# A change to a kernel

A Trainium2 kernel in raw Bass. Each change is traced through the code before it is run; then its result is given, and at the end why.

## The inputs

From the reference program:

~~~python
kernel_name = 'mk_xattn_ffn_d1_seqx_r8_1b0d84'
~~~

The reference program's inputs, by name, type and shape:

~~~text
x: float32 [64, 64, 256]
ctx_2048: float32 [64, 64, 256]
mask_BxSx4224_bf0: bool [64, 64, 528]
L0_xattn_wq: float32 [256, 256]
L0_xattn_wk: float32 [256, 256]
L0_xattn_wv: float32 [256, 256]
L0_xattn_wo: float32 [256, 256]
L0_ffn_router_weight: float32 [32, 256]
L0_ffn_w_gate: float32 [32, 256, 96]
L0_ffn_w_up: float32 [32, 256, 96]
L0_ffn_w_down: float32 [32, 96, 256]
L0_ffn_sw_gate: float32 [256, 512]
L0_ffn_sw_up: float32 [256, 512]
L0_ffn_sw_down: float32 [512, 256]
L0_ffn_sgate_w: float32 [256, 1]
~~~

## The kernel

This version passes the check below. Parts that the changes do not touch are left out, as marked.

~~~python
from contextlib import ExitStack
import numpy as np
import concourse.bass as bass
from concourse import mybir
ALU = mybir.AluOpType
ACT = mybir.ActivationFunctionType
AXIS = mybir.AxisListType
F32 = mybir.dt.float32
F32R = mybir.dt.float32r
BF16 = mybir.dt.bfloat16
F16 = mybir.dt.float16
I32 = mybir.dt.int32
U32 = mybir.dt.uint32
P = 128
D = 256
DC = D // P
SEQ = 64
EXPERTS = 32
# ... lines 19 to 24 stand in the diff
RING = 6
BLOCK_SCATTERS = 2 * TOP
def build_xattn_moe(nc, x, ctx, ctx_t, wq_t, wk_t, wv_t, wo_t, router_t, w_gate_up, w_down,
                    sw_gate_up, sw_down, sent, returned, out):
# ... lines 29 to 35 stand in the diff
    FB = FS // P
    EARLY = 3
# ... lines 38 to 49 stand in the diff
            return stack.enter_context(nc.sbuf_tensor(name, shape, dt))
        def sem(name):
# ... lines 52 to 61 left out
        hnt = sb("hnt", [P, DC, tokens])
        w_gu = sb("w_gu", [P, DC, EXPERTS, 2 * F])
# ... lines 64 to 68 left out
        arena = sb("arena", [P, 8192])
        w_dn = arena[0:F, 0:EXPERTS * D].rearrange("f (e d) -> f e d", e=EXPERTS)
# ... lines 71 to 86 left out
        arena2 = sb("arena2", [P, 4096])
        w_hi = [by_chunk(w_hi_all, n) for n in range(4)]
# ... lines 89 to 104 stand in the diff
        moments = sb("moments", [P, 2, 2])
        rstd = sb("rstd", [P, 2])
# ... lines 107 to 118 left out
        gate_den = sb("gate_den", [P, tiles])
# ... lines 120 to 127 left out
        before = sb("before", [P, P], F16)
        ones_h = sb("ones_h", [P, P], F16)
        onehot = sb("onehot", [P, 2, TOP, EXPERTS], F16)
        chosen = [sb(f"chosen{n}", [P, 2, EXPERTS], F16) for n in range(2)]
# ... lines 132 to 154 stand in the diff
        back = sb("back", [P, slot_tiles], I32)
        psum = [stack.enter_context(nc.psum_tensor(f"bank{i}", [P, 512], F32)) for i in range(8)]
        b_t, b_q, b_k, b_v, b_s, b_p, b_o, b_y = psum
# ... lines 158 to 165 stand in the diff
        gate_banks, up_banks, sum_banks = (b_q, b_s), (b_v, b_k), (b_y, b_o)
        S = {n: sem(n) for n in (
            "consts", "dve_consts", "no_rows", "shared_w", "expert_w", "down_w",
# ... lines 169 to 175 left out
            "onehot_ready", "chosen_ready", "taken_ready", "pos_psum", "pos_read", "slot_ready",
# ... lines 177 to 182 stand in the diff
        w_in = [sem(f"{w}_in") for w in ("wq", "wk", "wv", "wo", "router")]
# ... lines 184 to 186 left out
        rows_sent = [sem(f"rows_sent{u}") for u in range(RING)]
        tile_in = [sem(f"tile_in{u}") for u in range(RING)]
        down_sent = [sem(f"down_sent{u}") for u in range(DOWNS)]
        picked_in = [sem(f"picked_in{u}") for u in range(YR)]
        AMID, BEHIND = EARLY, EARLY + 1
        POOL_CONSTS = 17
        IDENT_MADE = 5
# ... lines 194 to 200 stand in the diff
        def there(b):
            return 0 <= b < blocks
# ... lines 203 to 210 stand in the diff
        assert len(TURNS) == groups - BEHIND and sum(map(sum, TURNS)) == tiles // 2
        def weighed_by(g, f):
            done = sum(map(sum, TURNS[:max(g - BEHIND, 0)]))
            return done + (sum(TURNS[g - BEHIND][:f + 1]) if g >= BEHIND else 0)
        block = stack.enter_context(nc.Block())
        @block.sync
        def _(sp):
            def load_x(b):
                u, n = b % 2, b // 2
                if n > 0:
                    sp.wait_ge(x_in[u], 16 * n)
                sp.dma_start(resid[:, 2 * b:2 * b + 2, :], x_v[:, 2 * b:2 * b + 2, :]) \
                    .then_inc(x_in[u], 16)
            def load_ctx_t(b):
                wait(sp, "scores_psum", b - 1)
                sp.dma_start(ctxt_sb[b % 2], ctx_t_v[:, :, 256 * b:256 * b + 256]) \
                    .then_inc(ctxt_in[b % 2], 16)
            def load_ctx(b):
                wait(sp, "o_psum", b - 1)
                sp.dma_start(ctx_sb[b % 2], ctx_v[:, 2 * b:2 * b + 2, :]).then_inc(ctx_in[b % 2], 16)
            load_x(0)
            for n in range(-2, blocks):
# ... lines 233 to 238 left out
                if n == 0:
                    sp.wait_ge(S["consts"], POOL_CONSTS)
                    sp.dma_start(sent_head, no_row.unsqueeze(1).broadcast_to([P, EXPERTS, ROW])) \
                        .then_inc(S["no_rows"], 16)
                if n in (3, 4):
                    c = n - 3
                    sp.dma_start(ws_gu[:, c, :], sw_gate_up[:, c, :]).then_inc(S["shared_w"], 16)
                if n == 5:
                    sp.dma_start(ws_d[:, :, :], sw_down).then_inc(S["shared_w"], 16)
                if n >= 0:
                    e = EXPERTS // blocks
                    sp.dma_start(w_gu[:, :, e * n:e * n + e, :], w_gate_up[:, :, e * n:e * n + e, :]) \
# ... lines 251 to 271 stand in the diff
            for i in range(tiles // 2):
                wait(sp, "pick_step", 2 * TOP * (i - YR + 1))
                sp.dma_start(picked[i % YR], returned_v[:, 2 * i:2 * i + 2, :, :]) \
                    .then_inc(picked_in[i % YR], 16)
            sp.wait_ge(S["pick_step"], TOP * tiles)
            for t in range(tiles - GT, tiles):
                sp.wait_ge(S["shared_added"], t + 1)
                sp.dma_start(out_v[:, t, :], tile_of(t)).then_inc(S["out_done"], 16)
            sp.wait_ge(S["out_done"], 16 * (groups - 1 + GT))
        @block.gpsimd
        def _(pool):
# ... lines 283 to 285 left out
            pool.memset(upto[:, :], 1.0).then_inc(c, 1)
# ... lines 287 to 309 left out
            pool.memset(ones_e[:, :], 1.0).then_inc(c, 1)
# ... lines 311 to 323 left out
            def number(b):
# ... lines 325 to 380 left out
        def _(act):
# ... lines 382 to 395 left out
            for n in range(-1, blocks + 2):
# ... lines 397 to 424 left out
                if there(n - 1):
                    wait(act, "y_psum", n - 1)
                    wait(act, "o_psum", n)
                    act.copy(ot_hi.rearrange("p c t -> p (c t)"), b_o[:, :]).then_inc(S["ot_ready"], 1)
                if there(n + 1):
                    wait(act, "k_psum", n + 2)
                    act.copy(kt.rearrange("p c t -> p (c t)"), b_k[:, :]).then_inc(S["kt_ready"], 1)
                if there(n - 2):
                    b = n - 2
                    wait(act, "hnt_psum", b + 1)
                    act.copy(hnt[:, :, 256 * b:256 * b + 256],
                             b_t[:, :].rearrange("p (c t) -> p c t", c=DC)).then_inc(S["hnt_ready"], 1)
# ... lines 437 to 442 left out
                if there(n - 2):
                    b = n - 2
                    wait(act, "logits_psum", b + 1)
                    act.copy(logits[:, 2 * b:2 * b + 2, :], logit_view).then_inc(S["logits_ready"], 1)
            shared_silu(0, 3)
            act.wait_ge(S["route_dve"], MARK["diffs"])
# ... lines 449 to 454 left out
            def expert_gt(pair):
                wait(act, "gu_psum", pair - 1)
                wait(act, "gt_psum", pair + 1)
                act.copy(gt[pair % 2].rearrange("p s c q -> p (s c q)"), gt_banks[pair % 2][:, :]) \
                    .then_inc(S["gt_ready"], 1)
            def expert_silu(pair):
                wait(act, "act_et_psum", pair - 1)
# ... lines 462 to 473 stand in the diff
                    act.activation(act_t[:, k // 2, :], b_s[:, :], ACT.Silu).then_inc(S["silu_ready"], 1)
            def store(g):
                act.wait_ge(S["pick_step"], TOP * GT * (g + 1))
                act.wait_ge(S["shared_added"], GT * (g + 1))
# ... lines 478 to 491 left out
        def _(pe):
# ... lines 493 to 499 left out
            def three_products(out_view, column, stationary, moving, late_sem=None, count=0):
                terms = [(0, 0), (0, 1), (1, 0)] if column else [(0, 0), (1, 0), (0, 1)]
                for n, (s_part, m_part) in enumerate(terms):
                    if n == 2 and late_sem is not None:
# ... lines 504 to 508 left out
            def shared_products(g, f, bank, first_column, done):
                at = first_column + P * f
# ... lines 511 to 545 left out
            for n in range(-1, blocks + 3):
# ... lines 547 to 557 left out
                if there(n):
# ... lines 559 to 564 left out
                    for j in range(2):
                        for c in range(DC):
                            for h in range(2):
                                at = P * j + SEQ * h
                                last = pe.matmul(scores[SEQ * h:SEQ * h + SEQ, j, :, SEQ * h:SEQ * h + SEQ],
                                                 qt[:, c, at:at + SEQ], keys_of[u][:, :, c, at:at + SEQ],
                                                 start=(c == 0), stop=(c == DC - 1),
                                                 tile_position=(0, SEQ * h))
                    last.then_inc(S["scores_psum"], 1)
                if there(n - 1):
# ... lines 575 to 577 left out
                    for j in range(2):
                        for s in range(2):
                            at = 256 * j + P * s
# ... lines 581 to 590 left out
                if there(n - 1):
# ... lines 592 to 596 left out
                    for c in range(DC):
                        for j in range(2):
                            at = 256 * c + P * j
# ... lines 600 to 637 left out
                if there(n - 2):
# ... lines 639 to 642 left out
                    for j in range(2):
                        at = 256 * b + P * j
# ... lines 645 to 648 left out
                if there(n - 3):
# ... lines 650 to 653 left out
                    wait(pe, "qt_ready", min(n + 2, blocks))
                    wait(pe, "silu_ready", n - blocks + 2 if (n - blocks) % 2 else n - blocks + 1)
# ... lines 656 to 660 left out
            wait(pe, "taken_ready", 2 * blocks)
# ... lines 662 to 664 left out
            for g in range(1, EARLY):
                for f in range(FB):
# ... lines 667 to 686 stand in the diff
                        at = 256 * s + P * c
                        last = pe.transpose(gt_banks[pair % 2][:, at:at + P],
                                            rows[:, u, s, P * c:P * c + P], ident[:, :])
# ... lines 690 to 697 stand in the diff
                return values
# ... lines 699 to 709 stand in the diff
                wait(pe, "act_et_ready", pair)
                for s in range(2):
                    last = pe.transpose(b_v[0:F, P * s:P * s + P],
                                        act_e[pair % 2][:, s, :], ident[:, :])
                last.then_inc(S["act_et_psum"], 1)
# ... lines 715 to 724 stand in the diff
                if t >= 0:
                    wait(pe, "shared_act", FB * g + FB)
                    wait(pe, "shared_added", GT * g + t)
                    for f in range(FB):
# ... lines 729 to 731 left out
                elif k % 2 == 0:
                    wait(pe, "shared_psum", g)
                    wait(pe, "silu_ready", FB * g + f)
                    wait(pe, "shared_act", FB * g + f)
                    shared_products(g, f, b_s, 0, "sg_psum")
                else:
                    wait(pe, "silu_ready", FB * g + f + 1)
# ... lines 739 to 743 left out
            pe.wait_ge(S["shared_added"], GT * EARLY)
            for pair in range(pairs):
# ... lines 746 to 751 left out
                if ahead:
# ... lines 753 to 763 stand in the diff
            shared_gate(BEHIND, 1)
            expert_down(pairs - 1, e[pairs - 1])
            shared_up(BEHIND, 0)
            pe.wait_ge(S["down_ready"], pairs - 1)
            shared_up(BEHIND, 1)
            pe.wait_ge(S["down_ready"], pairs)
# ... lines 770 to 774 left out
        def _(dve):
# ... lines 776 to 795 left out
            def shared_mul(g, f):
                wait(dve, "silu_ready", FB * g + f + 1)
                wait(dve, "su_psum", FB * g + f + 1)
# ... lines 799 to 808 left out
            for n in range(-2, blocks + 3):
# ... lines 810 to 910 left out
                if there(n - 3):
                    b = n - 3
                    wait(dve, "pos_read", b + 1)
                    with nc.allow_low_precision(reason="one whole number and zeros"):
                        dve.tensor_reduce(slot[:, 2 * b:2 * b + 2, :], slot_prod[:, :, :, :], AXIS.X,
                                          ALU.add).then_inc(S["slot_ready"], 1)
# ... lines 917 to 926 left out
            made = [0]
            def made_by(ins, mark=None):
                ins.then_inc(S["route_dve"], 1)
                made[0] += 1
                if mark is not None:
                    assert MARK[mark] == made[0], (mark, made[0])
                return made[0]
            def after(count):
                dve.wait_ge(S["route_dve"], count)
            made_by(dve.tensor_tensor(top_diff[:, :, :], top_val[:, :, 0:TOP],
                                      top_val[:, :, 0:1].broadcast_to([P, tiles, TOP]), ALU.subtract),
# ... lines 938 to 985 stand in the diff
            after(n)
            n = made_by(dve.reciprocal(shared_gate[:, :], gate_den[:, :]))
            made_by(dve.reciprocal(top_sum[:, :], top_sum[:, :]), "gate_den")
            after(made[0])
            made_by(dve.tensor_tensor(combine[:, :, :], combine[:, :, :],
                                      top_sum[:, :].unsqueeze(2).broadcast_to([P, tiles, TOP]),
                                      ALU.mult))
            shared_add(0)
            for g in range(1, EARLY):
                for f in range(2 if g == 1 else 0, FB):
# ... lines 996 to 1011 stand in the diff
                u = pair % DOWNS
                if pair >= DOWNS:
                    dve.wait_ge(down_sent[u], 32 * (pair // DOWNS))
                wait(dve, "down_psum", pair + 1)
                dve.tensor_copy(down_e[u].rearrange("p s d -> p (s d)"), down_banks[pair % 2][:, :]) \
                    .then_inc(S["down_ready"], 1)
            def back_of(half, step):
                u = 2 * half % RING
                first = 4 * half
# ... lines 1021 to 1027 stand in the diff
                                      .broadcast_to([P, 4, TOP]), ALU.is_equal) \
                        .then_inc(S["meant_ready"], 1)
                if step == 1:
                    wait(dve, "meant_ready", half + 1)
                    wait(dve, "back_ready", half)
                    dve.tensor_tensor(meant_no[:, :, :], meant[:, :, :], meta[:, :, TOP:2 * TOP],
                                      ALU.mult).then_inc(S["meant_no_ready"], 1)
                if step == 2:
                    wait(dve, "meant_no_ready", half + 1)
                    dve.tensor_reduce(back_to[:, :], meant_no[:, :, :], AXIS.X, ALU.add) \
                        .then_inc(S["back_to_ready"], 1)
                if step == 3:
                    wait(dve, "back_to_ready", half + 1)
                    dve.tensor_tensor(back[:, first:first + 4], back_to[:, :],
                                      slot_no[:, first:first + 4], ALU.max) \
                        .then_inc(S["back_ready"], 1)
            def unit_add(t):
                wait(dve, "unit_psum", t + 1)
# ... lines 1046 to 1057 stand in the diff
                    expert_act_copy(pair - 1)
# ... lines 1059 to 1064 stand in the diff
                    wait(dve, "silu_ready", FB * AMID + f + 1)
                    wait(dve, "su_psum", FB * AMID + f + 1)
                    dve.tensor_tensor(act_t[:, f, :], b_s[:, :], act_t[:, f, :], ALU.mult) \
# ... lines 1068 to 1075 stand in the diff
                wait(dve, "shared_added", GT * g)
                dve.wait_ge(picked_in[i % YR], 16 * (i // YR + 1))
                for k in range(TOP):
                    for j in range(2):
                        t = 2 * i + j
                        tile = tile_of(t)
                        if k > 0:
                            wait(dve, "pick_step", 2 * TOP * i + 2 * (k - 1) + j + 1)
# ... lines 1084 to 1087 left out
            for g in range(BEHIND, groups):
# ... lines 1089 to 1093 left out
                wait(dve, "pick_step", 2 * TOP * weighed)
                shared_add(g)
_OUT = ((64, 64, 256), "float32")
def kernel(x, ctx_2048, mask_BxSx4224_bf0, L0_xattn_wq, L0_xattn_wk, L0_xattn_wv, L0_xattn_wo,
# ... lines 1098 to 1106 left out
    experts, _, f = L0_ffn_w_gate.shape
# ... lines 1108 to 1124 left out
    nc = bacc.Bacc("TRN2", target_bir_lowering=False, num_devices=1)
# ... lines 1126 to 1132 stand in the diff
    r = run_bass_kernel_spmd(nc, [arrays], core_ids=[0])
    return r.results[0]["out"].reshape(_OUT[0])
~~~

## The check

Each version is built for the chip and then run in the instruction-level simulator with its race detector on. The run must end, and the outputs must be finite and agree with the reference within bounds. A version can fail by a data race, a semaphore race, a deadlock, NaN or inf, wrong values, a read of memory that it has not written, or a refusal by the build. The simulator fills memory that was never written with NaN and refuses most reads of bytes that still belong to an earlier tile.

## Change 1, to the kernel above

~~~diff
--- before.py
+++ after.py
@@ -19,6 +19,7 @@
 TOP = 4
 F = 96
 FS = 512
+QUARTER = 32
 EPS = 1e-5
 SCALE = 1.0 / 16.0
 ROW = D + 2 * TOP
@@ -29,7 +30,10 @@
     tokens = x.shape[0]
     tiles = tokens // P
     blocks = tiles // 2
-    slot_tiles = tokens * TOP // P + EXPERTS
+    slot_tiles = (tokens * TOP + QUARTER * EXPERTS) // P
+    whole_tiles = (tokens * TOP - (P - QUARTER) * EXPERTS) // P
+    mixed_tiles = slot_tiles - whole_tiles
+    columns = whole_tiles + 4 * mixed_tiles
     pairs = slot_tiles // 2
     groups = tokens // 512
     GT = 4
@@ -38,12 +42,15 @@
     SENT_A_STEP = 7
     DOWNS = 4
     YR = 4
+    FIRST_MIXED = 3
+    LEAD = 2 * FIRST_MIXED
     assert blocks >= RING and pairs % 4 == 0 and tokens * TOP == tiles * P * TOP
+    assert whole_tiles == LEAD + 3 * mixed_tiles + 2 and EARLY * 512 >= 4 * 2 * DC * F
     x_v = x.rearrange("(t p) d -> p t d", p=P)
     ctx_v = ctx.rearrange("(t p) d -> p t d", p=P)
     ctx_t_v = ctx_t.rearrange("(c p) t -> p c t", p=P)
     out_v = out.rearrange("(t p) d -> p t d", p=P)
-    sent_head = sent.rearrange("(e r) w -> r e w", r=tokens)[0:P]
+    sent_head = sent[0:EXPERTS * tokens].rearrange("(e r) w -> r e w", r=tokens)[0:P]
     returned_v = returned[P * slot_tiles:P * slot_tiles + tokens * TOP].rearrange("(t p k) d -> p t k d", p=P, k=TOP)
     with ExitStack() as stack:
         def sb(name, shape, dt=F32):
@@ -89,16 +96,20 @@
         w_lo = [by_chunk(w_lo_all, n) for n in range(4)]
         gt = [arena2[:, 512 * n:512 * n + 512].rearrange("p (s c q) -> p s c q", s=2, c=DC)
               for n in range(2)]
+        gu_copy = hnt[:, 0, 0:4 * DC * 2 * F].rearrange("p (q c f) -> p q c f", q=4, c=DC)
+        dn_copy = hnt[0:F, 1, 0:4 * D].rearrange("f (q d) -> f q d", q=4)
         down_e = [arena2[:, 1024 + 512 * n:1536 + 512 * n].rearrange("p (s d) -> p s d", s=2)
                   for n in range(DOWNS)]
         act_e = [arena2[:, 3072 + 192 * n:3264 + 192 * n].rearrange("p (s f) -> p s f", s=2)
                  for n in range(2)]
         tile_owner = arena2[:, 3712:3712 + slot_tiles]
-        tile_at = arena2[0:EXPERTS, 1024:1024 + slot_tiles]
-        tile_here = arena2[0:EXPERTS, 1024 + slot_tiles:1024 + 2 * slot_tiles]
-        tile_from = arena2[0:EXPERTS, 1536:1536 + slot_tiles]
-        tile_new = arena2[0:EXPERTS, 1536 + slot_tiles:1536 + 2 * slot_tiles]
-        tile_named = arena2[:, 2048:2048 + slot_tiles]
+        tile_at, tile_here, tile_from, tile_new, tile_no, mixed_at, mixed_here, mixed_new = (
+            arena2[0:EXPERTS, 1024 + columns * n:1024 + columns * n + columns] for n in range(8))
+        tile_named = arena2[:, 1024:1024 + columns]
+        row_of = arena2[:, 1024 + columns:1024 + 2 * columns].bitcast(I32)
+        expert_of = arena2[:, 1024 + 2 * columns:1024 + 3 * columns].bitcast(I32)
+        tile_row = arena[F:P, 0:columns].bitcast(I32)
+        tile_expert = arena[F:P, columns:2 * columns].bitcast(I32)
         rows = sb("rows", [P, RING, 2, ROW])
         no_row = rows[:, RING - 1, 0, :]
         stats = sb("stats", [P, 2, 6])
@@ -132,23 +143,23 @@
         taken = [sb(f"taken{n}", [P, 2, EXPERTS], F16) for n in range(2)]
         slot_prod = sb("slot_prod", [P, 2, TOP, EXPERTS])
         act_et = [arena2[0:F, 3456:3712].rearrange("p (s q) -> p s q", s=2),
-                  slot_prod[0:F, :, :, :].rearrange("p j k e -> p (j k e)").rearrange("p (s q) -> p s q", s=2)]
+                  slot_prod[0:F, :, :, :].rearrange("p j k e -> p (j k e)").rearrange("p (s q) -> p s q", s=2),
+                  hnt[0:F, 1, 4 * D:5 * D].rearrange("p (s q) -> p s q", s=2)]
         slot = sb("slot", [P, tiles, TOP], I32)
         upto = sb("upto", [EXPERTS, EXPERTS])
         ones_e = sb("ones_e", [EXPERTS, P])
         region = sb("region", [EXPERTS, 1])
         lane = sb("lane", [EXPERTS, 1])
         lanes_after = sb("lanes_after", [P, 1])
+        lanes_mixed = sb("lanes_mixed", [P, 1])
         slot_no = sb("slot_no", [P, slot_tiles])
         count_ci = sb("count_ci", [EXPERTS, 1], I32)
-        padded_ci = sb("padded_ci", [EXPERTS, 1], I32)
-        padded_c = sb("padded_c", [EXPERTS, 1])
-        last_c = sb("last_c", [EXPERTS, 1])
-        ends_c = sb("ends_c", [EXPERTS, 1])
-        starts_c = sb("starts_c", [EXPERTS, 1])
-        shift_c = sb("shift_c", [EXPERTS, 1])
-        tile_row = sb("tile_row", [P, slot_tiles], I32)
-        tile_expert = sb("tile_expert", [P, slot_tiles], I32)
+        padded_ci = sb("padded_ci", [EXPERTS, 2], I32)
+        padded_c = sb("padded_c", [EXPERTS, 2])
+        last_c = sb("last_c", [EXPERTS, 2])
+        ends_c = sb("ends_c", [EXPERTS, 2])
+        starts_c = sb("starts_c", [EXPERTS, 2])
+        shift_c = sb("shift_c", [EXPERTS, 2])
         meant = sb("meant", [P, 4, TOP])
         meant_no = sb("meant_no", [P, 4, TOP])
         back_to = sb("back_to", [P, 4])
@@ -158,8 +169,9 @@
         logit_view = b_p[:, 0:2 * (EXPERTS + 1)].rearrange("p (j e) -> p j e", j=2)
         pos_view = b_q[:, 0:2 * EXPERTS].rearrange("p (j e) -> p j e", j=2)
         count_view = b_p[0:EXPERTS, 400:401]
-        ends_view = b_p[0:EXPERTS, 404:405]
-        from_view, new_view = b_p[:, 0:slot_tiles], b_p[:, slot_tiles:2 * slot_tiles]
+        ends_view = b_p[0:EXPERTS, 404:406]
+        total_view = b_p[0:EXPERTS, 408:409]
+        from_view, new_view = b_p[:, 0:columns], b_p[:, columns:2 * columns]
         gt_banks = (b_t, b_p)
         gu_views = [bank[:, 0:4 * F].rearrange("p (s f) -> p s f", s=2) for bank in (b_q, b_o)]
         down_banks = (b_k, b_y)
@@ -177,6 +189,7 @@
             "count_psum", "ends_psum", "table_psum", "route_dve", "route_act", "tables_ready",
             "gt_psum", "gt_ready", "gu_psum", "gate_e_ready", "act_e_ready",
             "act_et_psum", "act_et_ready", "down_psum", "down_ready",
+            "gu_copied", "dn_copied_act", "dn_copied_dve",
             "meant_ready", "meant_no_ready", "back_to_ready", "back_ready",
             "sg_psum", "su_psum", "silu_ready", "shared_act", "shared_psum", "unit_psum", "shared_added",
             "pick_step", "out_done")}
@@ -194,7 +207,7 @@
         WARMING = 24
         WARMING_ON = 3
         DVE_CONSTS = 2
-        MARK = {"diffs": 1, "padded": 5, "from": 14, "gate_den": 18}
+        MARK = {"diffs": 1, "padded": 8, "from": 31, "gate_den": 35}
         def wait(eng, name, count):
             if count > 0:
                 eng.wait_ge(S[name], count)
@@ -203,8 +216,18 @@
         def tile_of(t):
             return resid[:, t, :]
         def unit_after(pair):
-            k = (pair - 4) // 6
-            return k if (pair - 4) % 6 == 0 and 0 <= k < 2 * FB + GT else None
+            k = (pair - 4) // 5
+            return k if (pair - 4) % 5 == 0 and 0 <= k < 2 * FB + GT else None
+        def mixed(pair):
+            return (pair - FIRST_MIXED) % 2 == 0 and 0 <= (pair - FIRST_MIXED) // 2 < mixed_tiles
+        def mixed_until(pair):
+            return min(max((pair - FIRST_MIXED) // 2 + 1, 0), mixed_tiles)
+        def column_of(pair):
+            return 2 * pair + 3 * mixed_until(pair - 1)
+        def tile_loads(pair):
+            return sum(5 if mixed(p) else 2 for p in range(pair % RING, pair + 1, RING))
+        def quarter(q):
+            return slice(QUARTER * q, QUARTER * q + QUARTER)
         def sums_until(g):
             return g - (1 if g > AMID else 0)
         TURNS = ((0, 1, 0, 3), (1, 1, 0, 3), (1, 1, 0, 2), (1, 1, 1, 0))
@@ -251,21 +274,23 @@
                         .then_inc(S["expert_w"], 16)
             sp.wait_ge(S["y_psum"], blocks)
             sp.dma_start(w_dn, w_down).then_inc(S["down_w"], 16)
-            sp.wait_ge(S["tables_ready"], 1)
+            sp.wait_ge(S["tables_ready"], 5)
             for u in range(RING):
                 sp.wait_ge(rows_sent[u], 16 * BLOCK_SCATTERS * len(range(u, blocks, RING)))
             for pair in range(pairs):
                 u = pair % RING
+                first, size = column_of(pair), QUARTER if mixed(pair) else P
                 _, at = nc.values_load_multi_w_load_instructions(
-                    tile_row[0:1, 2 * pair:2 * pair + 2], engines=[mybir.EngineType.SP],
-                    min_val=0, max_val=EXPERTS * tokens - P,
+                    tile_row[0:1, first:first + (5 if mixed(pair) else 2)], engines=[mybir.EngineType.SP],
+                    min_val=0, max_val=EXPERTS * tokens - size,
                     skip_runtime_bounds_check_because="a tile's first row is a row of an expert's "
                                                       "region, at most its count less a tile on")
                 wait(sp, "gt_psum", pair - RING + 1)
                 wait(sp, "back_ready", (pair - RING) // 2 + 1)
-                for s in range(2):
-                    sp.dma_start(rows[:, u, s, :], sent[bass.ds(at[s], P), :]) \
+                for q in range(P // size):
+                    sp.dma_start(rows[size * q:size * q + size, u, 0, :], sent[bass.ds(at[q], size), :]) \
                         .then_inc(tile_in[u], 16)
+                sp.dma_start(rows[:, u, 1, :], sent[bass.ds(at[P // size], P), :]).then_inc(tile_in[u], 16)
             sp.wait_ge(S["down_psum"], pairs)
             for u in range(DOWNS):
                 sp.wait_ge(down_sent[u], 32 * (pairs // DOWNS))
@@ -462,12 +487,47 @@
                 wait(act, "gu_psum", pair + 1)
                 act.activation(act_e[pair % 2], gu_views[pair % 2][:, :, 0:F], ACT.Silu) \
                     .then_inc(S["gate_e_ready"], 1)
+            copied_e = {}
+            def experts_to_copy(pair):
+                first = column_of(pair)
+                more = 7 if mixed(pair + 2) else 0
+                _, values = nc.values_load_multi_w_load_instructions(
+                    tile_expert[0:1, first:first + 4 + more], engines=[mybir.EngineType.Activation],
+                    min_val=0, max_val=EXPERTS - 1,
+                    skip_runtime_bounds_check_because="a tile's first row over the rows of a region "
+                                                      "is the number of an expert")
+                copied_e[pair], copied_e[pair + 2] = values[0:4], values[7:11]
+            def copy_gate_up(pair):
+                if pair == FIRST_MIXED:
+                    act.wait_ge(S["su_psum"], FB * EARLY)
+                    act.wait_ge(S["expert_w"], 16 * blocks)
+                wait(act, "gu_psum", pair - 1 if pair > FIRST_MIXED else 0)
+                for q in range(4):
+                    last = act.copy(gu_copy[:, q, :, :],
+                                    w_gu[:, :, bass.ds(copied_e[pair][q], 1), :]
+                                    .rearrange("p c e f -> p c (e f)"))
+                last.then_inc(S["gu_copied"], 1)
+            def copy_down(pair):
+                if pair == FIRST_MIXED:
+                    act.wait_ge(S["down_w"], 16)
+                wait(act, "down_psum", pair - 1 if pair > FIRST_MIXED else 0)
+                for q in (2, 3):
+                    last = act.copy(dn_copy[:, q, :], w_dn[:, bass.ds(copied_e[pair][q], 1), :]
+                                    .rearrange("f e d -> f (e d)"))
+                last.then_inc(S["dn_copied_act"], 1)
+            act.wait_ge(S["tables_ready"], 9)
             expert_gt(0)
             expert_gt(1)
             for pair in range(pairs):
                 expert_silu(pair)
                 if pair + 2 < pairs:
                     expert_gt(pair + 2)
+                if mixed(pair + 3) and (pair + 3 - FIRST_MIXED) % 4 == 0:
+                    experts_to_copy(pair + 3)
+                if mixed(pair + 2):
+                    copy_gate_up(pair + 2)
+                if mixed(pair - 2):
+                    copy_down(pair - 2)
                 k = unit_after(pair - 1)
                 if k is not None and k < 2 * FB and k % 2 == 0:
                     wait(act, "sg_psum", FB * AMID + k // 2 + 1)
@@ -667,20 +727,21 @@
                     shared_gate_up(g, f)
                     if g == 1 and f == 0:
                         pe.wait_ge(S["route_dve"], MARK["padded"])
-                        pe.matmul(ends_view, upto[:, :], padded_c[:, :], start=True, stop=True) \
-                            .then_inc(S["ends_psum"], 1)
+                        pe.matmul(ends_view, upto[:, :], padded_c[:, :], start=True, stop=True)
+                        pe.matmul(total_view, ones_e[:, 0:EXPERTS], padded_c[:, 0:1],
+                                  start=True, stop=True).then_inc(S["ends_psum"], 1)
                     if g == 1 and f == 1:
                         pe.wait_ge(S["route_dve"], MARK["from"])
                         pe.matmul(from_view, ones_e[:, :], tile_from, start=True, stop=True)
                         pe.matmul(new_view, ones_e[:, :], tile_new, start=True, stop=True) \
                             .then_inc(S["table_psum"], 1)
                 shared_down(g)
-            pe.wait_ge(S["tables_ready"], 4)
+            pe.wait_ge(S["tables_ready"], 10)
             pe.wait_ge(S["expert_w"], 16 * blocks)
             pe.wait_ge(S["down_w"], 16)
             def expert_transpose(pair, halves=(0, 1)):
                 u = pair % RING
-                pe.wait_ge(tile_in[u], 32 * (pair // RING + 1))
+                pe.wait_ge(tile_in[u], 16 * tile_loads(pair))
                 wait(pe, "gt_ready", pair - 1)
                 for s in halves:
                     for c in range(DC):
@@ -690,8 +751,9 @@
                 if 1 in halves:
                     last.then_inc(S["gt_psum"], 1)
             def experts_of(pair):
+                first = column_of(pair) + (4 if mixed(pair) else 0)
                 _, values = nc.values_load_multi_w_load_instructions(
-                    tile_expert[0:1, 2 * pair:2 * pair + 2], engines=[mybir.EngineType.PE],
+                    tile_expert[0:1, first:first + (1 if mixed(pair) else 2)], engines=[mybir.EngineType.PE],
                     min_val=0, max_val=EXPERTS - 1,
                     skip_runtime_bounds_check_because="a tile's first row over the rows of a region "
                                                       "is the number of an expert")
@@ -699,11 +761,21 @@
             def expert_up(pair, e):
                 wait(pe, "gt_ready", pair + 1)
                 wait(pe, "act_e_ready", pair - 1)
-                for s in range(2):
+                view, rows_t = gu_views[pair % 2], gt[pair % 2]
+                for s in (1, 0):
+                    if s == 0 and mixed(pair):
+                        wait(pe, "gu_copied", mixed_until(pair))
                     for c in range(DC):
-                        last = pe.matmul(gu_views[pair % 2][:, s, :], gt[pair % 2][:, s, c, :],
-                                         w_gu[:, c, bass.ds(e[s], 1), :].rearrange("p e f -> p (e f)"),
-                                         start=(c == 0), stop=(c == DC - 1))
+                        if s == 0 and mixed(pair):
+                            for q in range(4):
+                                last = pe.matmul(view[quarter(q), 0, :], rows_t[:, 0, c, quarter(q)],
+                                                 gu_copy[:, q, c, :], start=(c == 0), stop=(c == DC - 1),
+                                                 tile_position=(0, QUARTER * q))
+                        else:
+                            last = pe.matmul(view[:, s, :], rows_t[:, s, c, :],
+                                             w_gu[:, c, bass.ds(e[s - 2 + len(e)], 1), :]
+                                             .rearrange("p e f -> p (e f)"),
+                                             start=(c == 0), stop=(c == DC - 1))
                 last.then_inc(S["gu_psum"], 1)
             def expert_act_transpose(pair):
                 wait(pe, "act_e_ready", pair + 1)
@@ -715,10 +787,19 @@
             def expert_down(pair, e):
                 wait(pe, "down_ready", pair - 1)
                 wait(pe, "act_et_ready", pair + 1)
+                bank, act = down_banks[pair % 2], act_et[pair % 3]
+                if mixed(pair):
+                    wait(pe, "dn_copied_act", mixed_until(pair))
+                    wait(pe, "dn_copied_dve", mixed_until(pair))
                 for s in range(2):
-                    last = pe.matmul(down_banks[pair % 2][:, 256 * s:256 * s + 256], act_et[pair % 2][:, s, :],
-                                     w_dn[:, bass.ds(e[s], 1), :].rearrange("p e d -> p (e d)"),
-                                     start=True, stop=True)
+                    if s == 0 and mixed(pair):
+                        for q in range(4):
+                            pe.matmul(bank[quarter(q), 0:D], act[:, 0, quarter(q)], dn_copy[:, q, :],
+                                      start=True, stop=True, tile_position=(0, QUARTER * q))
+                    else:
+                        last = pe.matmul(bank[:, D * s:D * s + D], act[:, s, :],
+                                         w_dn[:, bass.ds(e[s - 2 + len(e)], 1), :].rearrange("p e d -> p (e d)"),
+                                         start=True, stop=True)
                 last.then_inc(S["down_psum"], 1)
             def shared_unit(k):
                 g, f, t = AMID, k // 2, k - 2 * FB
@@ -753,11 +834,12 @@
                     expert_transpose(pair + 2, halves=(1,))
                 if pair + 1 < pairs:
                     expert_up(pair + 1, e[pair + 1])
-                if pair > 1:
-                    expert_down(pair - 2, e[pair - 2])
+                if pair > 2:
+                    expert_down(pair - 3, e[pair - 3])
                 if unit_after(pair) is not None:
                     shared_unit(unit_after(pair))
             expert_act_transpose(pairs - 1)
+            expert_down(pairs - 3, e[pairs - 3])
             pe.wait_ge(S["shared_added"], GT * BEHIND)
             shared_gate(BEHIND, 0)
             expert_down(pairs - 2, e[pairs - 2])
@@ -938,48 +1020,110 @@
                     "diffs")
             shared_mul(0, 3)
             dve.wait_ge(S["count_psum"], 1)
-            n = made_by(dve.tensor_scalar(count_ci[:, :], count_view, region[:, :], float(P - 1),
+            n = made_by(dve.tensor_scalar(count_ci[:, :], count_view, region[:, :], float(QUARTER - 1),
                                           ALU.subtract, ALU.add))
             after(n)
-            n = made_by(dve.tensor_scalar(padded_ci[:, :], count_ci[:, :], 7, 7, ALU.logical_shift_right,
+            made_by(dve.tensor_scalar(padded_ci[:, 0:1], count_ci[:, :], 7, 7, ALU.logical_shift_right,
+                                      ALU.logical_shift_left))
+            n = made_by(dve.tensor_scalar(padded_ci[:, 1:2], count_ci[:, :], 5, 5, ALU.logical_shift_right,
                                           ALU.logical_shift_left))
             after(n)
-            made_by(dve.tensor_scalar(last_c[:, :], count_view, float(P), region[:, :], ALU.subtract,
+            made_by(dve.tensor_scalar(last_c[:, 0:1], count_view, float(P), region[:, :], ALU.subtract,
                                       ALU.max))
-            made_by(dve.tensor_copy(padded_c[:, :], padded_ci[:, :]), "padded")
+            made_by(dve.tensor_scalar(last_c[:, 1:2], count_view, float(QUARTER), region[:, :],
+                                      ALU.subtract, ALU.max))
+            made_by(dve.tensor_copy(padded_c[:, 0:1], padded_ci[:, 0:1]))
+            made_by(dve.tensor_tensor(padded_c[:, 1:2], padded_ci[:, 1:2], padded_ci[:, 0:1],
+                                      ALU.subtract), "padded")
+            wide, narrow = slice(0, whole_tiles), slice(whole_tiles, columns)
+            made_by(dve.tensor_scalar(tile_no[:, wide], slot_no[0:EXPERTS, 0:whole_tiles], lane[:, :],
+                                      float(P * whole_tiles), ALU.subtract, ALU.subtract))
+            made_by(dve.tensor_scalar(tile_no[:, narrow], slot_no[0:EXPERTS, 0:4 * mixed_tiles], lane[:, :],
+                                      QUARTER / P, ALU.subtract, ALU.mult))
             dve.wait_ge(S["ends_psum"], 1)
-            n = made_by(dve.tensor_tensor(ends_c[:, :], ends_view, lane[:, :], ALU.add))
+            made_by(dve.tensor_scalar(ends_c[:, :], ends_view, float(P * whole_tiles), None, ALU.subtract))
+            after(made[0])
+            n = made_by(dve.tensor_tensor(ends_c[:, 1:2], ends_c[:, 1:2], total_view, ALU.add))
             after(n)
             n = made_by(dve.tensor_tensor(starts_c[:, :], ends_c[:, :], padded_c[:, :], ALU.subtract))
             after(n)
-            made_by(dve.tensor_tensor(shift_c[:, :], starts_c[:, :], region[:, :], ALU.subtract))
-            tile_no = slot_no[0:EXPERTS, :]
-            n = made_by(dve.tensor_scalar(tile_here, tile_no, starts_c[:, :], None, ALU.is_ge))
+            n = made_by(dve.tensor_scalar(shift_c[:, :], starts_c[:, :], region[:, :], None, ALU.subtract))
             after(n)
-            n = made_by(dve.tensor_scalar(tile_at, tile_no, shift_c[:, :], last_c[:, :],
-                                          ALU.subtract, ALU.min))
-            n = made_by(dve.scalar_tensor_tensor(tile_here, tile_no, ends_c[:, :], tile_here,
-                                                 ALU.is_lt, ALU.mult))
+            made_by(dve.tensor_tensor(shift_c[:, 1:2], shift_c[:, 1:2], padded_c[:, 0:1], ALU.subtract))
+            made_by(dve.tensor_scalar(tile_here, tile_no, starts_c[:, 0:1], None, ALU.is_ge))
+            n = made_by(dve.tensor_scalar(mixed_here[:, narrow], tile_no[:, narrow], starts_c[:, 1:2], None,
+                                          ALU.is_ge))
+            after(n)
+            made_by(dve.tensor_scalar(tile_at[:, wide], tile_no[:, wide], shift_c[:, 0:1], last_c[:, 0:1],
+                                      ALU.subtract, ALU.min))
+            made_by(dve.tensor_scalar(tile_at[:, narrow], tile_no[:, narrow], shift_c[:, 0:1], last_c[:, 1:2],
+                                      ALU.subtract, ALU.min))
+            made_by(dve.tensor_scalar(mixed_at[:, narrow], tile_no[:, narrow], shift_c[:, 1:2], last_c[:, 1:2],
+                                      ALU.subtract, ALU.min))
+            made_by(dve.scalar_tensor_tensor(tile_here, tile_no, ends_c[:, 0:1], tile_here,
+                                             ALU.is_lt, ALU.mult))
+            n = made_by(dve.scalar_tensor_tensor(mixed_here[:, narrow], tile_no[:, narrow], ends_c[:, 1:2],
+                                                 mixed_here[:, narrow], ALU.is_lt, ALU.mult))
             after(n)
             made_by(dve.tensor_tensor(tile_from, tile_at, tile_here, ALU.mult))
-            n = made_by(dve.scalar_tensor_tensor(tile_new, tile_at, shift_c[:, :], tile_no,
-                                                 ALU.add, ALU.subtract))
+            made_by(dve.scalar_tensor_tensor(tile_new, tile_at, shift_c[:, 0:1], tile_no,
+                                             ALU.add, ALU.subtract))
+            n = made_by(dve.scalar_tensor_tensor(mixed_new[:, narrow], mixed_at[:, narrow], shift_c[:, 1:2],
+                                                 tile_no[:, narrow], ALU.add, ALU.subtract))
             after(n)
-            made_by(dve.scalar_tensor_tensor(tile_new, tile_new, float(P), tile_here, ALU.add, ALU.mult),
+            made_by(dve.tensor_tensor(mixed_at[:, narrow], mixed_at[:, narrow], mixed_here[:, narrow], ALU.mult))
+            made_by(dve.scalar_tensor_tensor(tile_new[:, wide], tile_new[:, wide], float(P),
+                                             tile_here[:, wide], ALU.add, ALU.mult))
+            made_by(dve.scalar_tensor_tensor(tile_new[:, narrow], tile_new[:, narrow], float(QUARTER),
+                                             tile_here[:, narrow], ALU.add, ALU.mult))
+            n = made_by(dve.scalar_tensor_tensor(mixed_new[:, narrow], mixed_new[:, narrow], float(QUARTER),
+                                                 mixed_here[:, narrow], ALU.add, ALU.mult))
+            after(n)
+            made_by(dve.tensor_tensor(tile_from[:, narrow], tile_from[:, narrow], mixed_at[:, narrow], ALU.add))
+            made_by(dve.tensor_tensor(tile_new[:, narrow], tile_new[:, narrow], mixed_new[:, narrow], ALU.add),
                     "from")
             shared_mul(1, 0)
             shared_mul(1, 1)
             dve.wait_ge(S["table_psum"], 1)
-            dve.tensor_copy(tile_row[:, :], from_view).then_inc(S["tables_ready"], 1)
-            dve.wait_ge(S["tables_ready"], 1)
-            dve.tensor_scalar(tile_expert[:, :], tile_row[:, :], tokens.bit_length() - 1, None,
+            def in_place(table, lo, hi):
+                return table[:, lo:hi].rearrange("p (g s) -> p g s", g=mixed_tiles)
+            middle = slice(LEAD, LEAD + 3 * mixed_tiles)
+            turns = in_place(tile_row, LEAD, columns - 2)
+            dve.tensor_copy(row_of, from_view).then_inc(S["tables_ready"], 1)
+            dve.tensor_copy(tile_row[:, 0:LEAD], from_view[F:P, 0:LEAD]).then_inc(S["tables_ready"], 1)
+            dve.tensor_copy(turns[:, :, 0:4], in_place(from_view[F:P, :], whole_tiles, columns)) \
+                .then_inc(S["tables_ready"], 1)
+            dve.tensor_copy(turns[:, :, 4:7], in_place(from_view[F:P, :], middle.start, middle.stop)) \
+                .then_inc(S["tables_ready"], 1)
+            dve.tensor_copy(tile_row[:, columns - 2:columns], from_view[F:P, middle.stop:whole_tiles]) \
+                .then_inc(S["tables_ready"], 1)
+            for q in range(4):
+                last = dve.tensor_scalar(lanes_mixed[quarter(q), :], lanes_after[quarter(q), :],
+                                         float(QUARTER * q - F), None, ALU.add)
+            last.then_inc(S["tables_ready"], 1)
+            dve.wait_ge(S["tables_ready"], 5)
+            dve.tensor_scalar(expert_of, row_of, tokens.bit_length() - 1, None,
                               ALU.logical_shift_right).then_inc(S["tables_ready"], 1)
-            dve.wait_ge(S["tables_ready"], 2)
-            dve.tensor_scalar(tile_named, tile_expert[:, :], 1.0, None, ALU.add) \
+            dve.tensor_scalar(tile_expert, tile_row, tokens.bit_length() - 1, None,
+                              ALU.logical_shift_right).then_inc(S["tables_ready"], 1)
+            dve.wait_ge(S["tables_ready"], 7)
+            dve.tensor_scalar(tile_named, expert_of, 1.0, None, ALU.add) \
                 .then_inc(S["tables_ready"], 1)
-            dve.wait_ge(S["tables_ready"], 3)
-            dve.scalar_tensor_tensor(tile_owner, new_view, lanes_after[:, :], tile_named,
-                                     ALU.is_gt, ALU.mult).then_inc(S["tables_ready"], 1)
+            dve.wait_ge(S["tables_ready"], 9)
+            def owned(place, news, lanes, names):
+                return dve.scalar_tensor_tensor(place, news, lanes, names, ALU.is_gt, ALU.mult)
+            places = in_place(tile_owner, LEAD, slot_tiles - 2)
+            owned(tile_owner[:, 0:LEAD], new_view[:, 0:LEAD], lanes_after[:, :], tile_named[:, 0:LEAD])
+            owned(places[:, :, 1:4], in_place(new_view, middle.start, middle.stop), lanes_after[:, :],
+                  in_place(tile_named, middle.start, middle.stop))
+            owned(tile_owner[:, slot_tiles - 2:slot_tiles], new_view[:, middle.stop:whole_tiles],
+                  lanes_after[:, :], tile_named[:, middle.stop:whole_tiles])
+            for q in range(4):
+                last = owned(places[quarter(q), :, 0],
+                             in_place(new_view[quarter(q), :], whole_tiles, columns)[:, :, q],
+                             lanes_mixed[quarter(q), :],
+                             in_place(tile_named[quarter(q), :], whole_tiles, columns)[:, :, q])
+            last.then_inc(S["tables_ready"], 1)
             dve.wait_ge(S["route_act"], 2)
             made_by(dve.tensor_reduce(top_sum[:, :], combine[:, :, :], AXIS.X, ALU.add))
             n = made_by(dve.tensor_scalar(gate_den[:, :], gate_den[:, :], 1.0, None, ALU.add))
@@ -996,16 +1140,16 @@
                     shared_mul(g, f)
                 if g + 1 < EARLY:
                     shared_add(g)
-            dve.wait_ge(S["tables_ready"], 4)
+            dve.wait_ge(S["tables_ready"], 10)
             shared_add(EARLY - 1)
             def expert_act(pair):
                 wait(dve, "gate_e_ready", pair + 1)
                 dve.tensor_tensor(act_e[pair % 2], gu_views[pair % 2][:, :, F:2 * F], act_e[pair % 2],
                                   ALU.mult).then_inc(S["act_e_ready"], 1)
             def expert_act_copy(pair):
-                wait(dve, "down_psum", pair - 1)
+                wait(dve, "down_psum", pair - 2)
                 wait(dve, "act_et_psum", pair + 1)
-                dve.tensor_copy(act_et[pair % 2].rearrange("p s q -> p (s q)"),
+                dve.tensor_copy(act_et[pair % 3].rearrange("p s q -> p (s q)"),
                                 b_v[0:F, 0:2 * P]) \
                     .then_inc(S["act_et_ready"], 1)
             def expert_down_copy(pair):
@@ -1021,7 +1165,7 @@
                 meta = rows[:, u:u + 2, :, D:ROW].rearrange("p u s w -> p (u s) w")
                 if step == 0:
                     for v in range(2):
-                        dve.wait_ge(tile_in[u + v], 32 * ((2 * half + v) // RING + 1))
+                        dve.wait_ge(tile_in[u + v], 16 * tile_loads(2 * half + v))
                     wait(dve, "meant_no_ready", half)
                     dve.tensor_tensor(meant[:, :, :], meta[:, :, 0:TOP],
                                       tile_owner[:, first:first + 4].unsqueeze(2)
@@ -1046,12 +1190,30 @@
                 tile = tile_of(GT * AMID + t)
                 dve.scalar_tensor_tensor(tile, b_s[:, 0:256], shared_gate[:, GT * AMID + t:GT * AMID + t + 1],
                                          tile, ALU.mult, ALU.add).then_inc(S["shared_added"], 1)
+            copied_e = {}
+            def experts_to_copy(pair):
+                first = column_of(pair)
+                more = 7 if mixed(pair + 2) else 0
+                _, values = nc.values_load_multi_w_load_instructions(
+                    tile_expert[0:1, first:first + 2 + more], engines=[mybir.EngineType.DVE],
+                    min_val=0, max_val=EXPERTS - 1,
+                    skip_runtime_bounds_check_because="a tile's first row over the rows of a region "
+                                                      "is the number of an expert")
+                copied_e[pair], copied_e[pair + 2] = values[0:2], values[7:9]
+            def copy_down(pair):
+                if pair == FIRST_MIXED:
+                    dve.wait_ge(S["down_w"], 16)
+                wait(dve, "down_psum", pair - 1 if pair > FIRST_MIXED else 0)
+                for q in (0, 1):
+                    last = dve.tensor_copy(dn_copy[:, q, :], w_dn[:, bass.ds(copied_e[pair][q], 1), :]
+                                           .rearrange("f e d -> f (e d)"))
+                last.then_inc(S["dn_copied_dve"], 1)
             for pair in range(pairs):
                 expert_act(pair)
                 if pair % 2 == 0:
                     back_of(pair // 2, 0)
-                if pair > 2:
-                    expert_down_copy(pair - 3)
+                if pair > 3:
+                    expert_down_copy(pair - 4)
                 if pair % 2 == 0:
                     back_of(pair // 2, 1)
                 if pair > 0:
@@ -1059,6 +1221,10 @@
                 if pair % 2 == 0:
                     back_of(pair // 2, 2)
                     back_of(pair // 2, 3)
+                if mixed(pair - 2):
+                    if (pair - 2 - FIRST_MIXED) % 4 == 0:
+                        experts_to_copy(pair - 2)
+                    copy_down(pair - 2)
                 k = unit_after(pair - 1)
                 if k is not None and k < 2 * FB and k % 2 == 1:
                     f = k // 2
@@ -1068,8 +1234,9 @@
                         .then_inc(S["shared_act"], 1)
                 if k is not None and k >= 2 * FB:
                     unit_add(k - 2 * FB)
+            expert_down_copy(pairs - 4)
+            expert_act_copy(pairs - 1)
             expert_down_copy(pairs - 3)
-            expert_act_copy(pairs - 1)
             expert_down_copy(pairs - 2)
             expert_down_copy(pairs - 1)
             def weigh(i, g):
@@ -1126,7 +1293,7 @@
     args = {name: nc.dram_tensor(name, a.shape, mybir.dt.from_np(a.dtype), kind="ExternalInput").ap()
             for name, a in arrays.items()}
     tokens = xs.shape[0]
-    sent = nc.dram_tensor("sent", (EXPERTS * tokens, ROW), F32, kind="Internal").ap()
+    sent = nc.dram_tensor("sent", (EXPERTS * tokens + P, ROW), F32, kind="Internal").ap()
     returned = nc.dram_tensor("returned", (2 * tokens * TOP + EXPERTS * P, width), F32, kind="Internal").ap()
     out = nc.dram_tensor("out", (tokens, width), F32, kind="ExternalOutput").ap()
     build_xattn_moe(nc, **args, sent=sent, returned=returned, out=out)
~~~

### Trace

1. The hunks, in order.
- Constants: `QUARTER`; `slot_tiles`, `whole_tiles`, `mixed_tiles`, `columns`, one assert, `sent_head`.
- Views: `gu_copy`, `dn_copy`, `act_et[2]` in `hnt`; eight [32, columns] tables plus `tile_named`, `row_of`, `expert_of` in `arena2`; `tile_row`, `tile_expert` in `arena[96:128]`; two-column `*_c` tensors; `lanes_mixed`; `total_view` and wider `from_view`/`new_view` in `b_p`.
- Semaphores `gu_copied`, `dn_copied_act`, `dn_copied_dve`; new MARKs; helper functions.
- SP: five loads for a mixed pair. ACT: weight copies. PE: quarter matmuls, down products three pairs late. DVE: new tables, copies, reordered tail. `sent` grows by P rows.

2. Sizes. tokens = 4096, tiles 32, blocks 16. `slot_tiles` = (16384+1024)/128 = 136, `whole_tiles` = (16384-3072)/128 = 104, `mixed_tiles` = 32, `columns` = 232, pairs = 68. The asserts read 68 % 4 = 0, 104 = 6+96+2, and 1536 >= 1536. Eight tables end at 1024+1856 = 2880, below `act_e` at 3072. `new_view` ends at 464 of 512. SBUF use does not grow: two tables leave their own tensors.

3. Column order. `column_of(3)` = 6, `column_of(4)` = 8+3 = 11, `column_of(5)` = 10+3 = 13, `column_of(67)` = 134+96 = 230 = columns-2. Mixed pairs are 3, 5, ..., 65. `turns` covers 6..230 = 32 groups of 7: four quarters, then three whole tiles. Pair 3 takes 4+1 and pair 4 takes 2, which agrees. `places` covers 6..134 = 32 groups of 4, with the mixed tile first; pair 3 holds tiles 6 (mixed) and 7. It agrees.

4. MARK counts. diffs 1, `count_ci` 2, `padded_ci` 3-4, `last_c` 5-6, `padded_c` 7-8: "padded" 8. `tile_no` 9-10, ends 11-12, starts 13, shift 14-15, here 16-17, at 18-20, here 21-22, `tile_from` 23, new 24-25, 26 to 29 the products, 30-31 the sums: "from" 31. Then 32, 33, 34, and "gate_den" 35. The asserts hold.

5. Does each same-engine read have its wait, since the Trainium skill's VectorE page says the DRAIN does not protect a read-after-write? `ends_c[:, 1:2]` follows `after(made[0])` = 11; starts follows 12; `shift_c` follows 13; its second column follows 14. `tile_at` follows `after(17)`, past 15. 23-25 follow 22; 26-29 follow 25; 30-31 follow 29. All covered.

6. Arithmetic. With `slot_no` taken as 128t+p, as its role as a spare destination suggests (its fill is left out), wide `tile_no` = 128t-13312 and narrow = 32t'. Surplus whole tiles begin at coordinate 0, and the remainders begin at total-13312 through `total_view`. Count 130: 161 gives 128 whole and 32 left; the quarter starts at min(128, 98) = 98, new = 98-128+32 = 2. `lanes_mixed` = (127-p)+32q-96 = 31-i, so lanes 30 and 31 are owned, rows 128 and 129. Count 100 split in quarters: the last one starts at 68 with new = 4, rows 96..99. The two kinds exclude each other, so the sums at 30-31 add one nonzero term. Whole tiles sum to at least 104; quarters end by 16384+992 < 17408. Correct.

7. Unwritten DRAM? Starts are clamped to count-128 or count-32, or to the region start, whose first 128 rows `sent_head` prefills. Unused columns read row 0 of expert 0, also prefilled. A whole load in a mixed pair carries the bound 131072-32; plus 128 it ends at 131168, inside 131200.

8. `b_p` overlap: `new_view` (232:464) covers 400, 404:406 and 408. Are these still needed? `count_view` is last read by 5-6, and `ends_view`/`total_view` by 11-12; PE waits `MARK["from"]` = 31. The ends matmul starts after 8, and 9-10 read no PSUM. `total_view` with start clears only bits, leaving the finished `ends_view` data. Closed.

9. Table aliases. `expert_of` covers `tile_from`; PE has read that by `table_psum`. `row_of` covers `tile_here`, last read by 28; `tile_named` covers `tile_at`, last read at 24. `tables_ready`: five copies give 5, `lanes_mixed` 6, `expert_of` 7, `tile_expert` 8, `tile_named` 9, owners 10. SP's 5 covers `tile_row`, ACT's 9 covers `tile_expert`, PE and DVE take 10. One in-order engine makes all the increments. `tile_row` is on partitions 96..127; `w_dn` fills 0..95, so they are disjoint. Earlier arena views are left out, but SP hands the arena over after `y_psum` and DVE writes much later, after `table_psum`.

10. `hnt` reuse. `gu_copy` covers chunk 0 tokens 0..1535, exactly groups 0-2. ACT waits `su_psum` 12. `act_et[2]` ends at 1280 in chunk 1; DVE has passed `shared_add(EARLY - 1)`, whose wait is left out but which consumes PE's product for group 2. AMID = 3 begins at token 1536. No overlap.

11. Copy reuse. For mixed m, `copy_gate_up(m)` waits `gu_psum` m-1, so up(m-2) is finished. `copy_down(m)` waits `down_psum` m-1, so down(m-2) is finished. m = 5: 4 and 4, covering pair 3. ACT writes q 2,3 and DVE q 0,1; PE waits both at `mixed_until(5)` = 2. ACT loads 11 experts from column 6: values 0:4 and 7:11 are columns 6..9 and 13..16. DVE takes 0:2 and 7:9 of nine. Pair 3's registers are used at ACT trip 5, after pair 7's load at trip 4; distinct values must stay live, about 20, and the allocator is not printed.

12. Quarter matmuls. Do starts destroy a neighbour? The PSUM page of the Trainium skill says a first matmul clears bits over bank × written quadrants. s=1 is complete before s=0 starts; for each q, c=0 clears quadrant q only and c=1 then adds there. Down products are single matmuls. Output partitions 32q match `tile_position=(0, QUARTER * q)`; K is 128 or 96 from row 0. In `e[s - 2 + len(e)]`, length 1 gives e[0] for s=1.

13. `act_et` has three slots: `expert_act_copy(p)` waits `down_psum` p-2, so down(p-3), the same slot, is done. p = 67: slot 1, 65 covers pair 64. Down banks: down(p) waits `down_ready` p-1, covering copy p-2.

14. Deadlock, middle trip. Part of the PE loop (746-751) is left out. up(m) is in PE trip m-1 and its copy in ACT trip m-2, which needs up(m-2) from PE trip m-3 and transpose(m) from m-2. down(m) is in PE trip m+3; ACT copies in m+2 after gt(m+4), needing down(m-2) of PE trip m+1. DVE copies in m+2 after act copy m+1, needing the same. down(m-2) needs `down_ready` m-3, copy m-4 of DVE trip m. All point backwards.

15. Tail: loop downs reach 64 and DVE copies 63. down(65) needs `down_ready` 64 and both copies at 32, made in trip 67. DVE: copy 64, act copy 67 (`down_psum` 65), copy 65 (66). down(66) needs 65, down(67) needs 66. Then 66 and 67 are copied. No cycle.

16. Loads: `tile_loads(3)` = 5, `tile_loads(9)` = 10; PE and DVE wait 80 and 160, the full totals. The refill of a slot still waits on `gt_psum` and `back_ready`. `unit_after` places its 12 units at pairs 4..59. `returned_v` ends at 33792 < 36864.

17. Weighed: no fault found. The riskiest new access is the reuse of `hnt` as weight copies, closed by `act.wait_ge(S["su_psum"], FB * EARLY)` and the `gu_psum`/`down_psum` waits. What remains is register liveness and the builder's view of 32-column tiles with K = 96. The forecast is a pass.

Verdict before the run: it passes the check (chance of passing: 82 in 100).

### Result

The version passed the check. It also gave the right result on a Trainium2 chip.

## Why change 1 passed

A near version failed with a data race:

~~~text
PsumBankConflict: PSUM bank conflict (core 0): PE WRITE(bank5) and the earlier DVE READ(bank5) both use PSUM bank 5, partitions 0-31, and nothing orders them: the earlier instruction is DVE instruction #482 and engine PE is only synchronized with DVE instructions through #481.
Prior Instruction I-13534 : DVE TensorScalarPtr out=[dt.float32@last_c_set+1:[[2, 32], [1, 1]]] in=[dt.float32@bank5_set+400:[[512, 32], [1, 1]], 32, dt.float32@region_set:[[1, 32], [1, 1]]] op0=AluOpType.subtract reverse0=False op1=AluOpType.max reverse1=False apply_transpose=False is_tensor_scalar_addr=False is_scalar_tensor_tensor=False is_tensor_tensor_scan=False negate_second_output=False  update:S[route_dve]++1
[cut]
~~~

From that version to this one:

~~~diff
--- before.py
+++ after.py
@@ -208,5 +208,5 @@
         WARMING_ON = 3
         DVE_CONSTS = 2
-        MARK = {"diffs": 1, "padded": 7, "from": 31, "gate_den": 35}
+        MARK = {"diffs": 1, "padded": 8, "from": 31, "gate_den": 35}
         def wait(eng, name, count):
             if count > 0:
@@ -1031,9 +1031,9 @@
             made_by(dve.tensor_scalar(last_c[:, 0:1], count_view, float(P), region[:, :], ALU.subtract,
                                       ALU.max))
+            made_by(dve.tensor_scalar(last_c[:, 1:2], count_view, float(QUARTER), region[:, :],
+                                      ALU.subtract, ALU.max))
             made_by(dve.tensor_copy(padded_c[:, 0:1], padded_ci[:, 0:1]))
             made_by(dve.tensor_tensor(padded_c[:, 1:2], padded_ci[:, 1:2], padded_ci[:, 0:1],
                                       ALU.subtract), "padded")
-            made_by(dve.tensor_scalar(last_c[:, 1:2], count_view, float(QUARTER), region[:, :],
-                                      ALU.subtract, ALU.max))
             wide, narrow = slice(0, whole_tiles), slice(whole_tiles, columns)
             made_by(dve.tensor_scalar(tile_no[:, wide], slot_no[0:EXPERTS, 0:whole_tiles], lane[:, :],
~~~

The easiest place to break is PSUM bank 5, `b_p`. It holds `count_view`, which DVE reads, and also `ends_view` and `total_view`, which PE writes. The only thing that holds PE back from those writes is `pe.wait_ge(S["route_dve"], MARK["padded"])`, so every DVE read of `count_view` must be counted in that mark.

Here the counts are: `count_ci` 2, `padded_ci` 3 and 4, the two `last_c` columns 5 and 6, `padded_c` 7 and 8. With the mark at 8, both `last_c` reads are covered. The next two, 9 and 10, read `slot_no` and not PSUM.

In the near version the mark was 7, and the second `last_c` column was made after it, as number 8. PE could then start the ends matmul while that read was open. The message names exactly this read: a DVE `TensorScalarPtr` writing `last_c_set+1`, reading `bank5_set+400`, with PE synchronized only through the DVE instruction before it. The PE instruction is not printed in full; it is likely the ends matmul.

The words differ (400 against 404 on), but the PSUM page makes bank × quadrant the unit of conflict, for a read against a PE write too. That rule comes from the skill page and the message. On a chip, by the same page, the two accesses would collide if they overlapped in time, with an error status and possibly wrong read data; no chip run of the near version is shown.

The trace in hindsight. The forecast was right. Step 8 decided it: "The ends matmul starts after 8", with `count_view` last read by 5-6, resting on the count in step 4. That is the order the near version lacked. Step 17 ranked the `hnt` reuse as riskiest, while the near failure lay in bank 5. The pass settles the builder doubts left open in steps 11 and 17: register liveness, and 32-column tiles with K = 96. Steps 9, 10 and 14 rested partly on left-out lines, and step 6 took the fill of `slot_no` from its role.

To carry over. When a change adds or moves an engine's read of a PSUM bank near a counted mark that releases PE to write that bank, recount the marks and check that every such read, at any column of the bank and the same quadrant, comes at or before the mark, unless it stands behind a wait for that PE write.
